# A change to a kernel

A Trainium2 kernel in Tile. Each change is traced through the code before it is run; then its result is given, and at the end why.

## The inputs

From the reference program:

~~~python
kernel_name = 'mk_xattn_ffn_d2_seqx_r4_55fe3f'
~~~

The reference program's inputs, by name, type and shape:

~~~text
x: float32 [4, 1024, 256]
ctx_1024: float32 [4, 64, 256]
mask_Bx1xSxS2_ik0: int32 [4, 1, 1024, 64]
L0_xattn_Wq: float32 [256, 256]
L0_xattn_bq: float32 [256]
L0_xattn_Wk: float32 [256, 256]
L0_xattn_bk: float32 [256]
L0_xattn_Wv: float32 [256, 256]
L0_xattn_bv: float32 [256]
L0_xattn_Wo: float32 [256, 256]
L0_xattn_bo: float32 [256]
L0_ffn_q_w: float32 [256, 256]
L0_ffn_k_w: float32 [256, 256]
L0_ffn_v_w: float32 [256, 256]
L0_ffn_out_w: float32 [256, 256]
L0_ffn_gate_w: float32 [256, 256]
L0_ffn_gate_b: float32 [256]
L0_ffn_scale_w: float32 [16, 16]
L0_ffn_n1_g: float32 [256]
L0_ffn_n1_b: float32 [256]
L0_ffn_n2_g: float32 [256]
L0_ffn_n2_b: float32 [256]
L0_ffn_moe_gate_w: float32 [256, 8]
L0_ffn_moe_gate_b: float32 [8]
L0_ffn_w1: float32 [8, 256, 512]
L0_ffn_b1: float32 [8, 512]
L0_ffn_ln_g: float32 [8, 512]
L0_ffn_ln_b: float32 [8, 512]
L0_ffn_w2: float32 [8, 512, 256]
L0_ffn_b2: float32 [8, 256]
L0_ffn_res_scale: float32 [8]
L1_xattn_Wq: float32 [256, 256]
L1_xattn_bq: float32 [256]
L1_xattn_Wk: float32 [256, 256]
L1_xattn_bk: float32 [256]
L1_xattn_Wv: float32 [256, 256]
L1_xattn_bv: float32 [256]
L1_xattn_Wo: float32 [256, 256]
L1_xattn_bo: float32 [256]
L1_ffn_Wg: float32 [8, 256]
L1_ffn_W1: float32 [8, 512, 256]
L1_ffn_W2: float32 [8, 256, 512]
L1_ffn_W3: float32 [8, 512, 256]
~~~

## The kernel

This version passes the check below. Parts that the changes do not touch are left out, as marked.

~~~python
from contextlib import ExitStack, contextmanager
import concourse.bass as bass
import concourse.tile as tile
from concourse import bass_isa, mybir
from concourse._compat import with_exitstack
from concourse.masks import make_identity
F32 = mybir.dt.float32
I32 = mybir.dt.int32
AF = mybir.ActivationFunctionType
ALU = mybir.AluOpType
AX = mybir.AxisListType
PSUM = bass.MemoryType.PSUM
DRAM = bass.MemoryType.DRAM
P = 128
B, S, D, H, HD = 4, 1024, 256, 16, 16
SK = 64
NT = B * S // P
TB = S // P
E, FF = 8, 512
NSLOT = NT + E - 1
CAP = B * S // E
EPS = 1e-5
NEG = -1e9
XS = D + 1
XW = D + E
ROWS = ["bo0", "bv0", "bo1", "bv1", "gb", "n1g", "n1b", "n2g", "n2b"]
def pipeline(bodies):
    bodies, live, done = iter(bodies), [], object()
    while True:
        body = next(bodies, None)
        if body is not None:
            live.append(body)
        if not live:
            break
        live = [g for g in live if next(g, done) is not done]
def rest(n):
    return (iter(()) for _ in range(n))
# ... lines 38 to 57 left out
):
    nc = tc.nc
    const = ctx.enter_context(tc.tile_pool(name="const", bufs=1))
    small = ctx.enter_context(tc.tile_pool(name="small", bufs=6))
    dram = ctx.enter_context(tc.tile_pool(name="dram", bufs=1, space=DRAM))
    banks = {}
    @contextmanager
    def psum(stage, **bufs):
        with ExitStack() as stack:
            for tag, n in bufs.items():
                banks[tag] = stack.enter_context(tc.tile_pool(name=f"{stage}_{tag}", bufs=n, space=PSUM))
            yield
    def new(pool, shape, tag, dt=F32, bufs=None):
        return pool.tile(shape, dt, tag=tag, name=tag, bufs=bufs)
    def two_banks():
        return new(banks["two_banks"], [P, 1024], "two_banks")
    def bank():
        return new(banks["bank"], [P, 512], "bank")
    in_order = set()
    def placed(engine, ins):
        return tc.keep_in_program_order(ins) if engine in in_order else ins
    def matmul(*args, **kw):
        return placed(nc.tensor, nc.tensor.matmul(*args, **kw))
    def transpose(*args):
        return placed(nc.tensor, nc.tensor.transpose(*args))
    def on_pool(ins):
        return placed(nc.gpsimd, ins)
    ident = new(const, [P, P], "ident")
    make_identity(nc, ident)
    ones = new(const, [P, P], "ones")
# ... lines 88 to 90 left out
    before = new(const, [P, P], "before")
# ... lines 92 to 122 left out
    xres = new(const, [P, NT, D], "xres")
# ... lines 124 to 135 left out
    next_row = new(const, [P, E], "next_row")
# ... lines 137 to 146 left out
    nc.gpsimd.memset(zeros, 0.0)
    def moments(src, mv, r):
        st = new(small, [P, 6], "bn_st")
        nc.vector.bn_stats(st, src)
        nc.vector.bn_aggr(mv, st)
        on_pool(nc.gpsimd.tensor_scalar(r, mv[:, 1:2], EPS, None, ALU.add))
        on_pool(nc.gpsimd.tensor_tensor(r, r, mhalf, ALU.pow))
    def normalise(dst, src):
        mv = new(small, [P, 2], "mv")
        r = new(small, [P, 1], "rstd")
        moments(src, mv, r)
        nc.vector.tensor_scalar(dst, src, mv[:, 0:1], r, ALU.subtract, ALU.mult)
    def transposed(pool, src, n, tag):
        ps = bank()
        for i in range(n):
            transpose(ps[:, i * P : (i + 1) * P], src[:, i * P : (i + 1) * P], ident)
        t = new(pool, [P, n, P], tag)
        nc.scalar.copy(t.rearrange("p n q -> p (n q)"), ps[:, : n * P])
        return t
    def product(ps, lhs_t, rhs, extra=None):
        n = lhs_t.shape[1]
        for c in range(n):
            matmul(ps, lhs_t[:, c, :], rhs[:, c, :], start=c == 0, stop=c == n - 1 and extra is None)
        if extra is not None:
            matmul(ps, extra[0], extra[1], start=False, stop=True)
    def gather(dst, src, idx):
        on_pool(
            nc.gpsimd.indirect_dma_start(
                out=dst, out_offset=None, in_=src[:], in_offset=bass.IndirectOffsetOnAxis(ap=idx, axis=0)
            )
        )
    def scatter(dst, idx, src, op=ALU.bypass):
        nc.gpsimd.indirect_dma_start(
            out=dst[:], out_offset=bass.IndirectOffsetOnAxis(ap=idx, axis=0), in_=src[:], in_offset=None, compute_op=op
        )
    def cross_keys(one, layer, xw, queue):
        bk = cols_sb[:, 4 * layer + 2 : 4 * layer + 4]
        w = new(one, [P, 2, 4 * D], f"xw{layer}")
        queue.dma_start(out=w, in_=xw.rearrange("(c p) n -> p c n", p=P))
        ws = [w[:, :, i * D : (i + 1) * D] for i in range(4)]
        k_t = new(one, [P, 2, B * SK], f"k_t{layer}")
        for m in range(2):
            ps = bank()
            product(ps[:, : B * SK], ws[1][:, :, m * P : (m + 1) * P], ctx_sb)
            nc.vector.tensor_scalar(k_t[:, m], ps[:, : B * SK], bk[:, m : m + 1], None, ALU.add)
        return ws, k_t
    def cross_attention(layer, ws, k_t, ahead=None, then=None):
        bq = cols_sb[:, 4 * layer : 4 * layer + 2]
        bo, bv = row[f"bo{layer}"], row[f"bv{layer}"]
        with tc.tile_pool(name=f"xb{layer}", bufs=3) as work:
            wq, _, wv, wo = ws
            def tiles_of_batches():
                for b in range(B):
# ... lines 200 to 229 left out
                    yield from (attend(b * TB + q, q, keys, vals_f, lim) for q in range(TB))
            def attend(t, q, keys, vals_f, lim):
                if ahead is not None:
                    yield from ahead(work, t)
# ... lines 234 to 307 left out
    def self_attention():
        with tc.tile_pool(name="sa1", bufs=1) as one, tc.tile_pool(name="sa2", bufs=2) as work:
            w_q, w_k, w_v, w_gate, w_out = (fw_sb[:, :, i * D : (i + 1) * D] for i in range(5))
            ROW, K1 = 32, HD + 1
            wqz = new(one, [P, 2, D + H], "wqz")
            nc.vector.tensor_copy(wqz[:, :, :D], w_q)
            sw_all = bank()
            for m in range(2):
                sw_b = new(work, [P, P], "xn")
                nc.vector.tensor_scalar(sw_b, ones, sw_col[:, m : m + 1], None, ALU.mult)
                matmul(sw_all[:, m * P : (m + 1) * P], sw_b, ident, start=True, stop=True)
            for c in range(2):
                prod = new(work, [P, D], "xn")
                nc.vector.tensor_tensor(prod, sw_all[:, :D], w_q[:, c, :], ALU.mult)
                nc.vector.tensor_reduce(wqz[:, c, D:], prod.rearrange("p (h d) -> p h d", d=HD), AX.X, ALU.add)
            gb_half = new(one, [P, 2], "gb_half")
            gb_t = bank()
            for m in range(2):
                transpose(gb_t[:, m * P : (m + 1) * P], row["gb"][:, m * P : (m + 1) * P], ident)
            nc.scalar.mul(gb_half, gb_t.rearrange("p (m q) -> p m q", q=P)[:, :2, 0], 0.5)
            k_rows = [new(one, [P, 4, S], f"k_rows{i}") for i in range(2)]
            vals_1 = [new(one, [P, TB * H * K1 + ROW], f"vals_1{i}") for i in range(2)]
            q_pad = [new(one, [P, 4, 4, ROW], f"q_pad{i}") for i in range(3)]
            for t in k_rows + vals_1:
                nc.gpsimd.memset(t, 1.0)
            for t in q_pad:
                nc.gpsimd.memset(t, 0.0)
            acc = new(banks["acc"], [P, 512], "acc")
            def batch(b):
                shapes = dict(mv=[P, TB, 2], rs=[P, TB], q=[P, TB, D])
                got = {n: new(work, s, n, bufs=3 if n in ("mv", "rs") else 2) for n, s in shapes.items()}
                v = vals_1[b % 2][:, : TB * H * K1].rearrange("p (t h d) -> p t h d", t=TB, d=K1)
                return got | dict(k=k_rows[b % 2], v=v, v_flat=vals_1[b % 2], o={})
            SWAP, PRODUCT, ROWS_OF, SHARE = 0.5, 1.25, 0.7, 0.8
            def enter(b, t, i):
                mv, rs = b["mv"][:, i], b["rs"][:, i : i + 1]
                moments(xres[:, t, :], mv, rs)
                xn = new(work, [P, D], "xn")
                nc.vector.tensor_scalar(xn, xres[:, t, :], mv[:, 0:1], rs, ALU.subtract, ALU.mult)
                yield 0
                yield 0
                xn_t = transposed(work, xn, 2, "xn_t")
                yield SWAP
                ps = bank()
                product(ps[:, : D + H], xn_t, wqz)
                sc = new(small, [P, H], "sc")
                nc.scalar.activation(sc, ps[:, D : D + H], AF.Tanh, scale=0.5)
                nc.vector.tensor_scalar(sc, sc, 0.25, 0.25, ALU.mult, ALU.add)
                nc.vector.tensor_tensor(
                    b["q"][:, i].rearrange("p (h d) -> p h d", d=HD),
                    ps[:, :D].rearrange("p (h d) -> p h d", d=HD),
                    sc.unsqueeze(2).to_broadcast([P, H, HD]),
                    ALU.mult,
                )
                yield PRODUCT
                ps = bank()
                product(ps[:, :D], xn_t, w_v)
                nc.vector.tensor_copy(b["v"][:, i, :, :HD], ps[:, :D].rearrange("p (h d) -> p h d", d=HD))
                yield PRODUCT
                ps = bank()
                for m in range(2):
                    product(ps[:, m * P : (m + 1) * P], w_k[:, :, m * P : (m + 1) * P], xn_t)
                if i % 4 == 0:
                    b["kst"] = new(work, [P, 2, 4 * P], "kst", bufs=1)
                kst, at = b["kst"], i % 4 * P
                nc.scalar.copy(kst[:, :, at : at + P], ps[:, :D].rearrange("p (m q) -> p m q", m=2))
                yield PRODUCT
                if i % 4 < 3:
                    return
                for h in range(H):
                    nc.sync.dma_start(
                        out=b["k"][h % 4 * ROW : h % 4 * ROW + HD, h // 4, (i - 3) * P : (i + 1) * P],
                        in_=kst[h % 8 * HD : (h % 8 + 1) * HD, h // 8, :],
                    )
            def rows_of(src, tag):
                ps = bank()
                for n in range(4):
                    transpose(ps[:, n * P : (n + 1) * P], src[:, n].rearrange("p j d -> p (j d)"), ident)
                t = new(work, [P, 4 * P], tag)
                nc.scalar.copy(t, ps)
                return t
            class Unit:
                def __init__(self, n, b):
                    self.b, self.half, self.g = b, n % 8 // 4, n % 4
                    self.pad = q_pad[n % 3]
                    self.es = []
                def spread(self):
                    q = self.b["q"][:, 4 * self.half : 4 * self.half + 4, 4 * HD * self.g : 4 * HD * (self.g + 1)]
                    nc.gpsimd.tensor_copy(self.pad[:, :, :, :HD], q.rearrange("p t (j d) -> p t j d", d=HD))
                    nc.gpsimd.memset(self.pad[:, :, :, HD : HD + 1], 0.0)
                    yield 0
                    yield 0
                    self.q1 = rows_of(self.pad, "q1")
                    self.part = new(small, [P, 4, 4, 2], "tops", bufs=3)
                    yield ROWS_OF
                def first(self, s, js):
                    i, half = s // 2, s % 2
                    for j in js:
                        ps = new(banks["first"], [P, 512], "first")
                        r = slice(j * ROW, (j + 1) * ROW)
                        matmul(
                            ps,
                            self.q1[r, i * P : (i + 1) * P],
                            self.b["k"][r, self.g, half * 512 : (half + 1) * 512],
                            start=True,
                            stop=True,
                        )
                        nc.vector.tensor_reduce(self.part[:, i, j, half : half + 1], ps, AX.X, ALU.max)
                def maxima(self):
                    nc.vector.tensor_reduce(self.pad[:, :, :, HD], self.part, AX.X, ALU.max, negate=True)
                    yield 0
                    self.q2 = rows_of(self.pad, "q2")
                    yield ROWS_OF
                def second(self, k, js):
                    if js[0] == 0:
                        self.es.append(new(work, [P, 4, 512], "e", bufs=3))
                    for j in js:
                        ps = bank()
                        r = slice(j * ROW, (j + 1) * ROW)
                        matmul(
                            ps, self.b["k"][r, self.g, k * P : (k + 1) * P], self.q2[r], start=True, stop=True
                        )
                        nc.scalar.activation(self.es[k][:, j], ps, AF.Exp)
                def weigh(self, k):
                    for j in range(4):
                        v = (k * H + 4 * self.g + j) * K1
                        matmul(
                            acc[j * ROW : (j + 1) * ROW],
                            self.b["v_flat"][:, v : v + ROW],
                            self.es[k][:, j],
                            start=k == 0,
                            stop=k == TB - 1,
                        )
                def done(self):
                    acc_sb = new(work, [P, 512], "acc_sb", bufs=1)
                    nc.scalar.copy(acc_sb, acc)
                    yield 0
                    ps = bank()
                    for n in range(4):
                        transpose(ps[:, n * P : (n + 1) * P], acc_sb[:, n * P : (n + 1) * P], ident)
                    ps4 = ps.rearrange("p (t j d) -> p t j d", t=4, d=ROW)
                    sums = new(small, [P, 4, 4], "sums", bufs=3)
                    nc.vector.reciprocal(sums, ps4[:, :, :, HD])
                    if self.g == 0:
                        self.b["o"][self.half] = new(work, [P, 4, D], "o", bufs=3)
                    o = self.b["o"][self.half][:, :, 4 * HD * self.g : 4 * HD * (self.g + 1)]
                    nc.vector.tensor_tensor(
                        o.rearrange("p t (j d) -> p t j d", d=HD),
                        ps4[:, :, :, :HD],
                        sums.unsqueeze(3).to_broadcast([P, 4, 4, HD]),
                        ALU.mult,
                    )
                    yield ROWS_OF
            def leave(b, t, i):
                o = b["o"][i // 4][:, i % 4]
                o_t = transposed(work, o, 2, "o_t")
                yield SWAP
                ps = bank()
                for m in range(2):
                    product(ps[:, m * P : (m + 1) * P], w_gate[:, :, m * P : (m + 1) * P], o_t)
                g_t = new(work, [P, 2, P], "g_t")
                for m in range(2):
                    nc.scalar.activation(
                        g_t[:, m], ps[:, m * P : (m + 1) * P], AF.Tanh, bias=gb_half[:, m : m + 1], scale=0.5
                    )
                nc.vector.scalar_tensor_tensor(g_t, g_t, 1.0, o_t, ALU.add, ALU.mult)
                yield PRODUCT
                src = new(work, [P, D], "src")
                nc.gpsimd.tensor_scalar(
                    src, xres[:, t, :], b["mv"][:, i, 0:1], b["rs"][:, i : i + 1], ALU.subtract, ALU.mult
                )
                ps = bank()
                product(ps[:, :D], g_t, w_out)
                nc.vector.scalar_tensor_tensor(src, ps[:, :D], 0.5, src, ALU.mult, ALU.add)
                normalise(src, src)
                xr_1 = new(work, [P, XS], "xr", bufs=8)
                xr = xr_1[:, :D]
                nc.gpsimd.tensor_tensor(xr, src, row["n1g"], ALU.mult)
                nc.gpsimd.tensor_tensor(xr, xr, row["n1b"], ALU.add)
                yield PRODUCT
                yield 0
                xr_t = transposed(work, xr, 2, "xr_t")
                yield SWAP
                ps = bank()
                product(ps[:, :E], xr_t, fw_sb[:, :, 5 * D : 5 * D + E])
                if i % 4 == 0:
                    b["lg"], b["xr"] = new(small, [P, 4, E], "lg", bufs=3), []
                b["xr"].append(xr_1)
                nc.vector.tensor_tensor(b["lg"][:, i % 4], ps[:, :E], moe_gb, ALU.add)
                yield SWAP
                if i % 4 == 3:
                    yield from route(t - 3, b["lg"], b["xr"])
# ... lines 500 to 504 left out
            def route(t, lg, xrs):
# ... lines 506 to 530 left out
                nc.vector.tensor_tensor(e, best[1], best[0], ALU.subtract)
                nc.scalar.activation(e, e, AF.Exp)
                yield 0
                ps = bank()
                n = 4 * E
                matmul(ps[:, :n], before, sel.rearrange("p t e -> p (t e)"), start=True, stop=False)
                matmul(ps[:, :n], ones, sums[:, :4].rearrange("p t e -> p (t e)"), start=False, stop=True)
                matmul(ps[:, n : n + E], ones, sums[:, 4], start=True, stop=True)
                nc.vector.tensor_scalar(wsum, e, 1.0, None, ALU.add)
                nc.vector.reciprocal(wsum, wsum)
                nc.vector.tensor_tensor(e, e, wsum, ALU.mult)
                nc.vector.tensor_tensor(wsum, wsum, e, ALU.add)
# ... lines 543 to 546 left out
                nc.vector.tensor_tensor(
                    rank,
                    ps[:, :n].rearrange("p (t e) -> p t e", e=E),
                    next_row.unsqueeze(1).to_broadcast(by_e),
                    ALU.add,
                )
                nc.vector.tensor_tensor(next_row, next_row, ps[:, n : n + E], ALU.add)
                nc.vector.tensor_tensor(rank, rank, sel, ALU.mult)
                nc.vector.tensor_reduce(place[:, t : t + 4], rank, AX.X, ALU.add)
                nc.vector.tensor_copy(place_i[:, t : t + 4], place[:, t : t + 4])
                for i, xr_1 in enumerate(xrs):
                    scatter(xs_d, place_i[:, t + i : t + i + 1], xr_1)
                yield 0
            LEAD, NU, PER = 11, 2 * 4 * B, 8 * TB
            batches = {0: batch(0)}
            units, starts = {}, {}
            def at(step, make):
                starts.setdefault(step, []).append(make)
            of_units, coming, leaving = [], [], []
            on_way = {0: [], 1: []}
            def on(step):
                spent = 0.0
                for g in list(of_units):
                    cost = next(g, None)
                    if cost is None:
                        of_units.remove(g)
                    spent += cost or 0.0
                last = step > 8 * NU + LEAD
                for i, waiting in enumerate((coming, leaving)):
                    now, first = on_way[i], True
                    for g in list(now):
                        if spent > SHARE and not last:
                            return
                        cost = next(g, None)
                        if cost is None:
                            now.remove(g)
                        spent += cost or 0.0
                    while waiting and waiting[0][0] <= step and (spent <= SHARE and len(now) < 2 or last and first):
                        now.append(waiting.pop(0)[1]())
                        spent += next(now[-1])
                        first = False
            pipeline(enter(batches[0], i, i) for i in range(TB))
            def begin(n):
                def make():
                    b = n // 8
                    if b not in batches:
                        batches[b] = batch(b)
                    units[n] = Unit(n, batches[b])
                    return units[n].spread()
                return make
            for n in range(NU):
                at(8 * n - 6, begin(n))
                at(8 * n + 8, lambda n=n: units[n].maxima())
                at(8 * n + 8 + LEAD, lambda n=n: units[n].done())
            for b in range(B):
                for i in range(TB):
                    if b:
                        def come(b=b, i=i):
                            if b not in batches:
                                batches[b] = batch(b)
                            return enter(batches[b], b * TB + i, i)
                        coming.append((PER * (b - 1) + 14, come))
                    out_at = PER * b + 8 * (i // 4 * 4 + 4) + LEAD + 3
                    leaving.append((out_at, lambda b=b, i=i: leave(batches[b], b * TB + i, i)))
            in_order.add(nc.tensor)
            for step in range(-6, 8 * NU + 80):
                n1, n2 = step // 8, (step - LEAD) // 8
                k2 = (step - LEAD) % 8
                u1, u2 = units.get(n1) if step >= 0 else None, units.get(n2) if step >= LEAD else None
                if u2:
                    u2.second(k2, (0, 1))
                if u1:
                    u1.first(step % 8, (2, 3))
                before_ = step - LEAD - 1
                if 0 <= before_ < 8 * NU:
                    units[before_ // 8].weigh(before_ % 8)
                if u2:
                    u2.second(k2, (2, 3))
                if u1:
                    u1.first(step % 8, (0, 1))
                of_units.extend(make() for make in starts.pop(step, ()))
                on(step)
            in_order.clear()
            assert not of_units and not starts and not coming and not leaving and not any(on_way.values())
    def ranks(pool, sel, tag):
        n = NT * E
        ps = bank()
        for i, tri in enumerate((before, ones)):
            matmul(ps[:, i * n : (i + 1) * n], tri, sel.rearrange("p t e -> p (t e)"), start=True, stop=True)
        sums = [new(pool, [P, NT, E], f"{tag}_sum{i}") for i in range(2)]
        nc.vector.tensor_copy(sums[0].rearrange("p t e -> p (t e)"), ps[:, n : 2 * n])
        step = 1
# ... lines 639 to 648 left out
    def routed_ffn():
        with tc.tile_pool(name="rf1", bufs=1) as one, tc.tile_pool(name="rf2", bufs=2) as work:
# ... lines 651 to 656 left out
            tiles = new(one, [P, E], "tiles")
# ... lines 658 to 747 left out
    def choosing_ffn(weights, load):
        by_e, each = [P, NT, E], [P, E]
        with tc.tile_pool(name="cf1", bufs=1) as one, tc.tile_pool(name="cf2", bufs=2) as work:
            def in_all(part):
                ps = bank()
                matmul(ps[:, :E], ones, part, start=True, stop=True)
                return ps[:, :E]
            def count(dst, limit, op):
                nc.vector.tensor_tensor(dst, score, limit.unsqueeze(1).to_broadcast(by_e), op)
                part = new(small, each, "part")
                nc.vector.tensor_reduce(part, dst.rearrange("p t e -> p e t"), AX.X, ALU.add)
                return in_all(part)
# ... lines 760 to 768 left out
            def reach(limit):
                n = new(small, [P, 1], "n_row")
                nc.vector.tensor_scalar(reached, score_f, limit.bitcast(F32), 0.0, ALU.is_ge, ALU.add, accum_out=n)
                ps = bank()
                matmul(ps[:, :1], same_e, n, start=True, stop=True)
                return ps[:, :1]
            def row_limit():
                return new(small, [P, 1], "row_limit", I32)
# ... lines 777 to 873 left out
    with psum("xa", two_banks=2, bank=4), tc.tile_pool(name="xa0", bufs=1) as xa0:
# ... lines 875 to 878 left out
    for e in range(E):
        rows_e = xs_d[e * NT * P : (e + 1) * NT * P].rearrange("(p n) d -> p n d", p=P)
        tc.keep_in_program_order(
            nc.sync.dma_start(out=rows_e, in_=zeros.unsqueeze(1).to_broadcast([P, NT, XS]))
        )
    with psum("sa", first=3, bank=4, acc=1):
        self_attention()
    ctx.enter_context(psum("rest", two_banks=2, bank=4))
    xa1 = ctx.enter_context(tc.tile_pool(name="xa1", bufs=1))
    ew = ctx.enter_context(tc.tile_pool(name="ew", bufs=3))
    keys_1 = cross_keys(xa1, 1, xw1, nc.scalar)
    def load(e, queue=nc.sync):
        tiles = []
        for src, c in ((e1, 2), (e2, 4), (e3, 2)):
            w = new(ew, [P, c, src.shape[2]], f"ew{len(tiles)}")
            queue.dma_start(out=w, in_=src[e].rearrange("(c p) n -> p c n", p=P))
            tiles.append(w)
        return tiles
    weights = {e: load(e, nc.scalar) for e in range(3)}
    routed_ffn()
    def add_ffn(work, t):
        y = new(work, [P, D], "y")
        gather(y, ys_d, pos[:, t : t + 1])
        yield
        on_pool(nc.gpsimd.tensor_tensor(xres[:, t, :], xres[:, t, :], y, ALU.add))
        yield
    def scores(work, t):
        nc.sync.dma_start(out=out[t * P : (t + 1) * P], in_=xres[:, t, :])
        xn = new(work, [P, D], "xn2")
        normalise(xn, xres[:, t, :])
        nc.sync.dma_start(out=tab_d[t * P : (t + 1) * P, :D], in_=xn)
        yield
        xn_t = transposed(work, xn, 2, "xn2_t")
        yield
        ps = bank()
        product(ps[:, :E], xn_t, fw_sb[:, :, 5 * D + E :])
        nc.vector.tensor_copy(score[:, t, :], ps[:, :E])
# ... lines 916 to 919 left out
def kernel(**inputs):
# ... lines 921 to 926 left out
    def xattn(layer, t):
        return _np.concatenate(
            [g[f"L{layer}_xattn_W{n}"].T if t else g[f"L{layer}_xattn_W{n}"] for n in "qkvo"], axis=1
        )
    def col(v):
        return v.reshape(-1, P).T
# ... lines 933 to 962 left out
    args = [
        nc.dram_tensor(k, a.shape, _mybir.dt.from_np(a.dtype), kind="ExternalInput").ap() for k, a in arrays.items()
    ]
    args.append(nc.dram_tensor("out_x", (B * S, D), F32, kind="ExternalOutput").ap())
# ... lines 967 to 971 left out
~~~

## The check

Each version is built for the chip and then run in the instruction-level simulator with its race detector on. The run must end, and the outputs must be finite and agree with the reference within bounds. A version can fail by a data race, a semaphore race, a deadlock, NaN or inf, wrong values, a read of memory that it has not written, or a refusal by the build. The simulator fills memory that was never written with NaN and refuses most reads of bytes that still belong to an earlier tile. Tile gives a tile its slot at its first write; tiles of one tag take their slots in the order in which the code first writes them, while other ready work may be reordered; a deadlock over slots is found when the kernel is built.

## Change 1, to the kernel above

~~~diff
--- before.py
+++ after.py
@@ -6,6 +6,7 @@
 from concourse.masks import make_identity
 F32 = mybir.dt.float32
 I32 = mybir.dt.int32
+F32R = mybir.dt.float32r
 AF = mybir.ActivationFunctionType
 ALU = mybir.AluOpType
 AX = mybir.AxisListType
@@ -73,6 +74,10 @@
         return new(banks["two_banks"], [P, 1024], "two_banks")
     def bank():
         return new(banks["bank"], [P, 512], "bank")
+    def side():
+        halves = banks["side_halves"]
+        halves.reverse()
+        return halves[0]
     in_order = set()
     def placed(engine, ins):
         return tc.keep_in_program_order(ins) if engine in in_order else ins
@@ -156,8 +161,8 @@
         r = new(small, [P, 1], "rstd")
         moments(src, mv, r)
         nc.vector.tensor_scalar(dst, src, mv[:, 0:1], r, ALU.subtract, ALU.mult)
-    def transposed(pool, src, n, tag):
-        ps = bank()
+    def transposed(pool, src, n, tag, room=None):
+        ps = (room or bank)()
         for i in range(n):
             transpose(ps[:, i * P : (i + 1) * P], src[:, i * P : (i + 1) * P], ident)
         t = new(pool, [P, n, P], tag)
@@ -308,126 +313,156 @@
     def self_attention():
         with tc.tile_pool(name="sa1", bufs=1) as one, tc.tile_pool(name="sa2", bufs=2) as work:
             w_q, w_k, w_v, w_gate, w_out = (fw_sb[:, :, i * D : (i + 1) * D] for i in range(5))
+            acc, shared = (new(banks[n], [P, 512], n) for n in ("acc", "side"))
+            banks["side_halves"] = [shared[:, :256], shared[:, 256:]]
             ROW, K1 = 32, HD + 1
-            wqz = new(one, [P, 2, D + H], "wqz")
-            nc.vector.tensor_copy(wqz[:, :, :D], w_q)
-            sw_all = bank()
+            wq4 = new(one, [P, 2, D], "wq4")
+            nc.vector.tensor_scalar(wq4, w_q, 0.25, None, ALU.mult)
+            wz = new(one, [P, 2, D], "wz")
+            sw_all = side()
             for m in range(2):
                 sw_b = new(work, [P, P], "xn")
                 nc.vector.tensor_scalar(sw_b, ones, sw_col[:, m : m + 1], None, ALU.mult)
                 matmul(sw_all[:, m * P : (m + 1) * P], sw_b, ident, start=True, stop=True)
             for c in range(2):
                 prod = new(work, [P, D], "xn")
-                nc.vector.tensor_tensor(prod, sw_all[:, :D], w_q[:, c, :], ALU.mult)
-                nc.vector.tensor_reduce(wqz[:, c, D:], prod.rearrange("p (h d) -> p h d", d=HD), AX.X, ALU.add)
+                nc.vector.tensor_tensor(prod, sw_all, w_q[:, c, :], ALU.mult)
+                z = new(small, [P, H], "z")
+                nc.vector.tensor_reduce(z, prod.rearrange("p (h d) -> p h d", d=HD), AX.X, ALU.add)
+                nc.vector.tensor_copy(
+                    wz[:, c].rearrange("p (h d) -> p h d", d=HD), z.unsqueeze(2).to_broadcast([P, H, HD])
+                )
             gb_half = new(one, [P, 2], "gb_half")
-            gb_t = bank()
+            gb_t = side()
             for m in range(2):
                 transpose(gb_t[:, m * P : (m + 1) * P], row["gb"][:, m * P : (m + 1) * P], ident)
             nc.scalar.mul(gb_half, gb_t.rearrange("p (m q) -> p m q", q=P)[:, :2, 0], 0.5)
-            k_rows = [new(one, [P, 4, S], f"k_rows{i}") for i in range(2)]
+            k_rows = [new(one, [P, 4, S], f"k_rows{i}", F32R) for i in range(2)]
             vals_1 = [new(one, [P, TB * H * K1 + ROW], f"vals_1{i}") for i in range(2)]
-            q_pad = [new(one, [P, 4, 4, ROW], f"q_pad{i}") for i in range(3)]
-            for t in k_rows + vals_1:
+            m_pad = new(one, [P, 4, 4, ROW], "m_pad")
+            for t in vals_1:
                 nc.gpsimd.memset(t, 1.0)
-            for t in q_pad:
-                nc.gpsimd.memset(t, 0.0)
-            acc = new(banks["acc"], [P, 512], "acc")
+            nc.gpsimd.memset(m_pad, 0.0)
+            ones_r = new(one, [P, P], "ones_r", F32R)
+            nc.vector.tensor_copy(ones_r, ones)
             def batch(b):
-                shapes = dict(mv=[P, TB, 2], rs=[P, TB], q=[P, TB, D])
-                got = {n: new(work, s, n, bufs=3 if n in ("mv", "rs") else 2) for n, s in shapes.items()}
+                shapes = dict(mv=[P, TB, 2], rs=[P, TB])
+                got = {n: new(work, s, n, bufs=3) for n, s in shapes.items()}
                 v = vals_1[b % 2][:, : TB * H * K1].rearrange("p (t h d) -> p t h d", t=TB, d=K1)
-                return got | dict(k=k_rows[b % 2], v=v, v_flat=vals_1[b % 2], o={})
-            SWAP, PRODUCT, ROWS_OF, SHARE = 0.5, 1.25, 0.7, 0.8
+                return got | dict(k=k_rows[b % 2], v=v, v_flat=vals_1[b % 2], o={}, q={}, entered=0)
+            SWAP, PRODUCT = 0.4, 1.1
+            def halves(dst, src):
+                nc.gpsimd.tensor_copy(dst[:, 0], src)
+                nc.gpsimd.tensor_tensor(dst[:, 1], src, dst[:, 0].bitcast(F32), ALU.subtract)
+            def turned(t):
+                return t.rearrange("p (m q) -> p m q", m=2)
+            def by_feature(w, xn_t):
+                ps = side()
+                for m in range(2):
+                    product(ps[:, m * P : (m + 1) * P], w[:, :, m * P : (m + 1) * P], xn_t)
+                return turned(ps)
             def enter(b, t, i):
                 mv, rs = b["mv"][:, i], b["rs"][:, i : i + 1]
                 moments(xres[:, t, :], mv, rs)
                 xn = new(work, [P, D], "xn")
-                nc.vector.tensor_scalar(xn, xres[:, t, :], mv[:, 0:1], rs, ALU.subtract, ALU.mult)
+                nc.gpsimd.tensor_scalar(xn, xres[:, t, :], mv[:, 0:1], rs, ALU.subtract, ALU.mult)
                 yield 0
                 yield 0
-                xn_t = transposed(work, xn, 2, "xn_t")
+                xn_t = transposed(work, xn, 2, "xn_t", side)
                 yield SWAP
-                ps = bank()
-                product(ps[:, : D + H], xn_t, wqz)
-                sc = new(small, [P, H], "sc")
-                nc.scalar.activation(sc, ps[:, D : D + H], AF.Tanh, scale=0.5)
-                nc.vector.tensor_scalar(sc, sc, 0.25, 0.25, ALU.mult, ALU.add)
-                nc.vector.tensor_tensor(
-                    b["q"][:, i].rearrange("p (h d) -> p h d", d=HD),
-                    ps[:, :D].rearrange("p (h d) -> p h d", d=HD),
-                    sc.unsqueeze(2).to_broadcast([P, H, HD]),
-                    ALU.mult,
-                )
+                th = new(work, [P, 2, P], "g_t")
+                nc.scalar.activation(th, by_feature(wz, xn_t), AF.Tanh, scale=0.5)
                 yield PRODUCT
-                ps = bank()
-                product(ps[:, :D], xn_t, w_v)
-                nc.vector.tensor_copy(b["v"][:, i, :, :HD], ps[:, :D].rearrange("p (h d) -> p h d", d=HD))
+                at = i % 4 * P
+                if at == 0:
+                    b["q"][i // 4] = new(work, [P, 2, 2, 4 * P], "qst", F32R, bufs=2)
+                q_f = new(work, [P, 2, P], "qk_f")
+                nc.vector.scalar_tensor_tensor(q_f, th, 1.0, by_feature(wq4, xn_t), ALU.add, ALU.mult)
+                halves(b["q"][i // 4][:, :, :, at : at + P], q_f)
                 yield PRODUCT
-                ps = bank()
-                for m in range(2):
-                    product(ps[:, m * P : (m + 1) * P], w_k[:, :, m * P : (m + 1) * P], xn_t)
-                if i % 4 == 0:
-                    b["kst"] = new(work, [P, 2, 4 * P], "kst", bufs=1)
-                kst, at = b["kst"], i % 4 * P
-                nc.scalar.copy(kst[:, :, at : at + P], ps[:, :D].rearrange("p (m q) -> p m q", m=2))
+                ps = side()
+                product(ps, xn_t, w_v)
+                nc.scalar.copy(b["v"][:, i, :, :HD], ps.rearrange("p (h d) -> p h d", d=HD))
                 yield PRODUCT
-                if i % 4 < 3:
+                if i % 2 == 0:
+                    b["kst"] = new(work, [P, 2, 2, 2 * P], "kst", F32R, bufs=1)
+                kst = b["kst"]
+                k_f = new(work, [P, 2, P], "qk_f")
+                nc.scalar.copy(k_f, by_feature(w_k, xn_t))
+                halves(kst[:, :, :, i % 2 * P : (i % 2 + 1) * P], k_f)
+                yield PRODUCT
+                b["entered"] += 1
+                if i % 2 == 0:
                     return
-                for h in range(H):
-                    nc.sync.dma_start(
-                        out=b["k"][h % 4 * ROW : h % 4 * ROW + HD, h // 4, (i - 3) * P : (i + 1) * P],
-                        in_=kst[h % 8 * HD : (h % 8 + 1) * HD, h // 8, :],
-                    )
-            def rows_of(src, tag):
-                ps = bank()
-                for n in range(4):
-                    transpose(ps[:, n * P : (n + 1) * P], src[:, n].rearrange("p j d -> p (j d)"), ident)
-                t = new(work, [P, 4 * P], tag)
-                nc.scalar.copy(t, ps)
-                return t
+                for g in range(4):
+                    for half in range(2):
+                        nc.sync.dma_start(
+                            out=b["k"].bitcast(F32)[half : P : 2, g, (i - 1) * P : (i + 1) * P],
+                            in_=kst.bitcast(F32)[g % 2 * 64 : g % 2 * 64 + 64, half, g // 2, :],
+                        )
             class Unit:
                 def __init__(self, n, b):
                     self.b, self.half, self.g = b, n % 8 // 4, n % 4
-                    self.pad = q_pad[n % 3]
-                    self.es = []
+                    self.pad = m_pad
+                    self.es, self.ps = [], {}
                 def spread(self):
-                    q = self.b["q"][:, 4 * self.half : 4 * self.half + 4, 4 * HD * self.g : 4 * HD * (self.g + 1)]
-                    nc.gpsimd.tensor_copy(self.pad[:, :, :, :HD], q.rearrange("p t (j d) -> p t j d", d=HD))
-                    nc.gpsimd.memset(self.pad[:, :, :, HD : HD + 1], 0.0)
+                    assert self.b["entered"] >= 4 * (self.half + 1)
+                    q = self.b["q"][self.half].bitcast(F32)
+                    self.q = new(work, [P, 2, 4 * P], "q_rows", F32R, bufs=4)
+                    for half in range(2):
+                        for r in range(2):
+                            nc.sync.dma_start(
+                                out=self.q.bitcast(F32)[r : P : 2, half, :],
+                                in_=q[self.g % 2 * 64 : self.g % 2 * 64 + 64, half, self.g // 2, :],
+                            )
+                    self.part = new(small, [P, 4, 4, 2], "tops", bufs=3)
                     yield 0
-                    yield 0
-                    self.q1 = rows_of(self.pad, "q1")
-                    self.part = new(small, [P, 4, 4, 2], "tops", bufs=3)
-                    yield ROWS_OF
-                def first(self, s, js):
-                    i, half = s // 2, s % 2
+                def first(self, s, js, half):
+                    assert self.b["entered"] == TB
+                    i, at = s // 2, s % 2
                     for j in js:
-                        ps = new(banks["first"], [P, 512], "first")
+                        if half == 0:
+                            self.ps[j] = new(banks["first"], [P, 512], "first")
                         r = slice(j * ROW, (j + 1) * ROW)
                         matmul(
-                            ps,
-                            self.q1[r, i * P : (i + 1) * P],
-                            self.b["k"][r, self.g, half * 512 : (half + 1) * 512],
-                            start=True,
-                            stop=True,
+                            self.ps[j],
+                            self.q[r, half, i * P : (i + 1) * P],
+                            self.b["k"][r, self.g, at * 512 : (at + 1) * 512],
+                            start=half == 0,
+                            stop=half == 1,
                         )
-                        nc.vector.tensor_reduce(self.part[:, i, j, half : half + 1], ps, AX.X, ALU.max)
+                        if half:
+                            nc.vector.tensor_reduce(self.part[:, i, j, at : at + 1], self.ps[j], AX.X, ALU.max)
                 def maxima(self):
-                    nc.vector.tensor_reduce(self.pad[:, :, :, HD], self.part, AX.X, ALU.max, negate=True)
+                    top = new(small, [P, 4, 4], "top4", bufs=2)
+                    nc.vector.tensor_reduce(top, self.part, AX.X, ALU.max, negate=True)
+                    lead = new(small, [P, 4, 4], "lead", F32R, bufs=2)
+                    nc.vector.tensor_copy(lead, top)
+                    nc.vector.tensor_copy(self.pad[:, :, :, 0], lead.bitcast(F32))
+                    nc.vector.tensor_tensor(self.pad[:, :, :, 1], top, lead.bitcast(F32), ALU.subtract)
                     yield 0
-                    self.q2 = rows_of(self.pad, "q2")
-                    yield ROWS_OF
-                def second(self, k, js):
-                    if js[0] == 0:
-                        self.es.append(new(work, [P, 4, 512], "e", bufs=3))
+                    self.m = new(work, [P, 4 * P], "m_rows", F32R)
+                    for n in range(2):
+                        ps = side()
+                        for i in range(2):
+                            src = self.pad[:, 2 * n + i].rearrange("p j d -> p (j d)")
+                            transpose(ps[:, i * P : (i + 1) * P], src, ident)
+                        nc.scalar.copy(self.m[:, 2 * n * P : 2 * (n + 1) * P], ps)
+                        yield SWAP
+                def second(self, k, js, part):
+                    if part == 0 and js[0] == 0:
+                        self.es.append(new(work, [P, 4, 512], "e"))
                     for j in js:
-                        ps = bank()
+                        if part == 0:
+                            self.ps[j, 2] = new(banks["second"], [P, 512], "second")
+                        ps = self.ps[j, 2]
                         r = slice(j * ROW, (j + 1) * ROW)
-                        matmul(
-                            ps, self.b["k"][r, self.g, k * P : (k + 1) * P], self.q2[r], start=True, stop=True
-                        )
-                        nc.scalar.activation(self.es[k][:, j], ps, AF.Exp)
+                        if part < 2:
+                            keys = self.b["k"][r, self.g, k * P : (k + 1) * P]
+                            matmul(ps, keys, self.q[r, part], start=part == 0, stop=False)
+                        else:
+                            matmul(ps, ones_r[r], self.m[r], start=False, stop=True)
+                            nc.scalar.activation(self.es[k][:, j], ps, AF.Exp)
                 def weigh(self, k):
                     for j in range(4):
                         v = (k * H + 4 * self.g + j) * K1
@@ -442,33 +477,33 @@
                     acc_sb = new(work, [P, 512], "acc_sb", bufs=1)
                     nc.scalar.copy(acc_sb, acc)
                     yield 0
-                    ps = bank()
-                    for n in range(4):
-                        transpose(ps[:, n * P : (n + 1) * P], acc_sb[:, n * P : (n + 1) * P], ident)
-                    ps4 = ps.rearrange("p (t j d) -> p t j d", t=4, d=ROW)
-                    sums = new(small, [P, 4, 4], "sums", bufs=3)
-                    nc.vector.reciprocal(sums, ps4[:, :, :, HD])
                     if self.g == 0:
-                        self.b["o"][self.half] = new(work, [P, 4, D], "o", bufs=3)
-                    o = self.b["o"][self.half][:, :, 4 * HD * self.g : 4 * HD * (self.g + 1)]
-                    nc.vector.tensor_tensor(
-                        o.rearrange("p t (j d) -> p t j d", d=HD),
-                        ps4[:, :, :, :HD],
-                        sums.unsqueeze(3).to_broadcast([P, 4, 4, HD]),
-                        ALU.mult,
-                    )
-                    yield ROWS_OF
+                        self.b["o"][self.half] = new(work, [P, 4, D], "o")
+                    for n in range(2):
+                        ps = side()
+                        for i in range(2):
+                            at = (2 * n + i) * P
+                            transpose(ps[:, i * P : (i + 1) * P], acc_sb[:, at : at + P], ident)
+                        ps4 = ps.rearrange("p (t j d) -> p t j d", t=2, d=ROW)
+                        sums = new(small, [P, 2, 4], "sums", bufs=3)
+                        nc.vector.reciprocal(sums, ps4[:, :, :, HD])
+                        o = self.b["o"][self.half][:, 2 * n : 2 * n + 2, 4 * HD * self.g : 4 * HD * (self.g + 1)]
+                        nc.vector.tensor_tensor(
+                            o.rearrange("p t (j d) -> p t j d", d=HD),
+                            ps4[:, :, :, :HD],
+                            sums.unsqueeze(3).to_broadcast([P, 2, 4, HD]),
+                            ALU.mult,
+                        )
+                        yield SWAP
             def leave(b, t, i):
                 o = b["o"][i // 4][:, i % 4]
-                o_t = transposed(work, o, 2, "o_t")
+                o_t = transposed(work, o, 2, "o_t", side)
                 yield SWAP
-                ps = bank()
-                for m in range(2):
-                    product(ps[:, m * P : (m + 1) * P], w_gate[:, :, m * P : (m + 1) * P], o_t)
+                ps = by_feature(w_gate, o_t)
                 g_t = new(work, [P, 2, P], "g_t")
                 for m in range(2):
                     nc.scalar.activation(
-                        g_t[:, m], ps[:, m * P : (m + 1) * P], AF.Tanh, bias=gb_half[:, m : m + 1], scale=0.5
+                        g_t[:, m], ps[:, m], AF.Tanh, bias=gb_half[:, m : m + 1], scale=0.5
                     )
                 nc.vector.scalar_tensor_tensor(g_t, g_t, 1.0, o_t, ALU.add, ALU.mult)
                 yield PRODUCT
@@ -476,19 +511,19 @@
                 nc.gpsimd.tensor_scalar(
                     src, xres[:, t, :], b["mv"][:, i, 0:1], b["rs"][:, i : i + 1], ALU.subtract, ALU.mult
                 )
-                ps = bank()
-                product(ps[:, :D], g_t, w_out)
-                nc.vector.scalar_tensor_tensor(src, ps[:, :D], 0.5, src, ALU.mult, ALU.add)
+                ps = side()
+                product(ps, g_t, w_out)
+                nc.vector.scalar_tensor_tensor(src, ps, 0.5, src, ALU.mult, ALU.add)
                 normalise(src, src)
-                xr_1 = new(work, [P, XS], "xr", bufs=8)
+                xr_1 = new(work, [P, XS], "xr", bufs=6)
                 xr = xr_1[:, :D]
                 nc.gpsimd.tensor_tensor(xr, src, row["n1g"], ALU.mult)
                 nc.gpsimd.tensor_tensor(xr, xr, row["n1b"], ALU.add)
                 yield PRODUCT
                 yield 0
-                xr_t = transposed(work, xr, 2, "xr_t")
+                xr_t = transposed(work, xr, 2, "xr_t", side)
                 yield SWAP
-                ps = bank()
+                ps = side()
                 product(ps[:, :E], xr_t, fw_sb[:, :, 5 * D : 5 * D + E])
                 if i % 4 == 0:
                     b["lg"], b["xr"] = new(small, [P, 4, E], "lg", bufs=3), []
@@ -531,11 +566,13 @@
                 nc.vector.tensor_tensor(e, best[1], best[0], ALU.subtract)
                 nc.scalar.activation(e, e, AF.Exp)
                 yield 0
-                ps = bank()
+                ps = side()
                 n = 4 * E
                 matmul(ps[:, :n], before, sel.rearrange("p t e -> p (t e)"), start=True, stop=False)
                 matmul(ps[:, :n], ones, sums[:, :4].rearrange("p t e -> p (t e)"), start=False, stop=True)
                 matmul(ps[:, n : n + E], ones, sums[:, 4], start=True, stop=True)
+                upto = new(small, [P, 5 * E], "upto", bufs=2)
+                nc.scalar.copy(upto, ps[:, : 5 * E])
                 nc.vector.tensor_scalar(wsum, e, 1.0, None, ALU.add)
                 nc.vector.reciprocal(wsum, wsum)
                 nc.vector.tensor_tensor(e, e, wsum, ALU.mult)
@@ -546,11 +583,11 @@
                 rank = new(small, by_e, "rank4", bufs=2)
                 nc.vector.tensor_tensor(
                     rank,
-                    ps[:, :n].rearrange("p (t e) -> p t e", e=E),
+                    upto[:, :n].rearrange("p (t e) -> p t e", e=E),
                     next_row.unsqueeze(1).to_broadcast(by_e),
                     ALU.add,
                 )
-                nc.vector.tensor_tensor(next_row, next_row, ps[:, n : n + E], ALU.add)
+                nc.vector.tensor_tensor(next_row, next_row, upto[:, n:], ALU.add)
                 nc.vector.tensor_tensor(rank, rank, sel, ALU.mult)
                 nc.vector.tensor_reduce(place[:, t : t + 4], rank, AX.X, ALU.add)
                 nc.vector.tensor_copy(place_i[:, t : t + 4], place[:, t : t + 4])
@@ -564,26 +601,29 @@
                 starts.setdefault(step, []).append(make)
             of_units, coming, leaving = [], [], []
             on_way = {0: [], 1: []}
+            RATE, ENOUGH, MOST, left = 1.3, 0.5, 1.8, [0.0]
             def on(step):
-                spent = 0.0
+                left[0] = min(left[0] + RATE, MOST)
                 for g in list(of_units):
                     cost = next(g, None)
                     if cost is None:
                         of_units.remove(g)
-                    spent += cost or 0.0
+                    left[0] -= cost or 0.0
                 last = step > 8 * NU + LEAD
                 for i, waiting in enumerate((coming, leaving)):
                     now, first = on_way[i], True
                     for g in list(now):
-                        if spent > SHARE and not last:
+                        if left[0] < ENOUGH and not last:
                             return
                         cost = next(g, None)
                         if cost is None:
                             now.remove(g)
-                        spent += cost or 0.0
-                    while waiting and waiting[0][0] <= step and (spent <= SHARE and len(now) < 2 or last and first):
+                        left[0] -= cost or 0.0
+                    while waiting and waiting[0][0] <= step and (
+                        left[0] >= ENOUGH and len(now) < 2 or last and first
+                    ):
                         now.append(waiting.pop(0)[1]())
-                        spent += next(now[-1])
+                        left[0] -= next(now[-1])
                         first = False
             pipeline(enter(batches[0], i, i) for i in range(TB))
             def begin(n):
@@ -605,7 +645,7 @@
                             if b not in batches:
                                 batches[b] = batch(b)
                             return enter(batches[b], b * TB + i, i)
-                        coming.append((PER * (b - 1) + 14, come))
+                        coming.append((PER * (b - 1) + 8, come))
                     out_at = PER * b + 8 * (i // 4 * 4 + 4) + LEAD + 3
                     leaving.append((out_at, lambda b=b, i=i: leave(batches[b], b * TB + i, i)))
             in_order.add(nc.tensor)
@@ -613,17 +653,17 @@
                 n1, n2 = step // 8, (step - LEAD) // 8
                 k2 = (step - LEAD) % 8
                 u1, u2 = units.get(n1) if step >= 0 else None, units.get(n2) if step >= LEAD else None
-                if u2:
-                    u2.second(k2, (0, 1))
-                if u1:
-                    u1.first(step % 8, (2, 3))
+                def round_(js, others):
+                    for part in range(3):
+                        if u2:
+                            u2.second(k2, js, part)
+                        if u1 and part < 2:
+                            u1.first(step % 8, others, part)
+                round_((0, 1), (2, 3))
                 before_ = step - LEAD - 1
                 if 0 <= before_ < 8 * NU:
                     units[before_ // 8].weigh(before_ % 8)
-                if u2:
-                    u2.second(k2, (2, 3))
-                if u1:
-                    u1.first(step % 8, (0, 1))
+                round_((2, 3), (0, 1))
                 of_units.extend(make() for make in starts.pop(step, ()))
                 on(step)
             in_order.clear()
@@ -881,7 +921,7 @@
         tc.keep_in_program_order(
             nc.sync.dma_start(out=rows_e, in_=zeros.unsqueeze(1).to_broadcast([P, NT, XS]))
         )
-    with psum("sa", first=3, bank=4, acc=1):
+    with psum("sa", first=3, second=3, acc=1, side=1):
         self_attention()
     ctx.enter_context(psum("rest", two_banks=2, bank=4))
     xa1 = ctx.enter_context(tc.tile_pool(name="xa1", bufs=1))
~~~

### Trace

1. The diff in order.
 - `F32R` is added. `side()` alternates two 256-column halves of one PSUM tile, and `transposed` gains `room`.
 - `wqz` becomes `wq4` and `wz`. `k_rows` becomes F32R and loses its memset; three `q_pad` become one `m_pad`; `ones_r` is new.
 - `enter` works feature-major: `g_t`, `qst` (bufs=2), `qk_f` (pool default, 2), `kst` (bufs=1).
 - `spread` fills `q_rows` (bufs=4) by DMA. `first` and `second` accumulate over two and three matmuls. `e` and `o` drop to 2 slots, `xr` to 6.
 - `done`, `leave` and `route` use `side()`; `route` copies to `upto`.
 - `on` becomes a budget (RATE 1.3, MOST 1.8); `coming` opens at 8 instead of 14. PSUM is first=3, second=3, acc=1, side=1.

2. PSUM: 3+3+1+1 = 8 banks of 2 KiB, exactly the 8 of a partition. `first` and `second` write [P,512] F32, one bank per tile. The count closes.

3. Is k fully written without its memset? `b["k"].bitcast(F32)[half : P : 2, g, ...]` for half 0 and 1 covers even and odd partitions, g covers 4 columns, pairs of i cover S. `kst[..64 rows, half, g // 2, :]` is 64 partitions by 256, matching. Partition 2d+half within a 32-row group holds the high or low part. Both sides are bitcast to F32, so the sync-queue DMA casts nothing; the Trainium skill ties casting to GpSimd only. Every byte has a writer.

4. Arithmetic. `q_rows` repeats one half on both parities, so `q[r, 0]` against k gives q_hi(k_hi+k_lo), and half 1 adds q_lo(k_hi+k_lo). `ones_r[r]` against `m` adds lead plus remainder, the other pad columns being zero. `(th+1)*0.25*q` equals the old `0.25*tanh+0.25` scale. Values agree.

5. Can one half's `start=True` spoil the other half's open group? The Trainium skill's PSUM page says `first_mm` clears the bits of the whole bank over the written quadrants. Each `product` runs its chunks without a yield, and route's two-matmul group ends before its next start. In the loop PE stays in program order; in the prologue both halves belong to one tile, where same-bank TensorE pairs keep queue order. No open group is cut.

6. Row tiles: `first` and `second` use row groups j, each j in its own bank, and a reused slot waits for its reader. `acc` uses full-K matmuls at different column tiles. No bank conflict appears.

7. Do the asserts hold? Batch b's eight `enter` bodies cost 4.8 each, 38.4 in all, starting at 64(b-1)+8, and coming goes before leaving. Net supply is about 1.1 a step, so all end near step 64(b-1)+48, before spread of unit 8b at 64b-6. The asserts hold.

8. Slot order of `qst`, two per batch, two slots. Batch 0 uses both. Batch 1's i=0 needs batch 0 half 0 released, hence spread of unit 3, which finds a fresh fourth `q_rows` slot. That resolves. Batch 1's i=4 needs batch 0 half 1 released, whose last reader is spread of unit 7 (`8*n-6` = step 50). Unit 7 is the eighth `q_rows`, so with 4 slots it needs unit 3's slot. Unit 3's `self.q` is last read by `second(7, ..., 1)`, at step 24+11+7 = 42, on PE in program order. Question: does anything on PE before step 42 depend on i=4's `qst`?

9. Budget run for batch 1. Units take 0.4 at steps ≡1,2 (from 9) and ≡4,5 (from 20) mod 8.
 - Step 8: i=0 and 1 enter at 1.8. Step 10 does both SWAPs; 11 both tanh; 12 to 14 i=0's q, v, k; 15 to 17 i=1's.
 - i=2 and 3 run from 16 to 28: i=2's k at 23, i=3's k at 27.
 - i=4 and 5 enter at 28. Step 30 transposes; 31 tanh; 32: i=4's `q_f` and the new `qst`; 33 its v; 34: its `k_f`; 35: i=5's `q_f`; 38: i=5's `k_f`.
 - i=6 and 7 enter at 39 and reach their transposes at 41. In a few places `left` is about 0.5 against ENOUGH, so rounding could shift a stage; taking the other branch shifts early stages but still puts i=5's `k_f` at 38 and i=6's transpose at 41.

10. What stalls? `halves(b["q"][1]...)` for i=4 makes the first write of the `qst` tile on gpsimd and cannot get a slot, so i=4's `q_f` is never released. i=5's `q_f` takes the other `qk_f` slot; its `halves` writes the same unplaced tile and also stalls. i=5's `k_f` at 38 then has no slot: `nc.scalar.copy(k_f, by_feature(w_k, xn_t))` cannot run, and its side half stays unread.

11. Does PE reach that half before step 42? At 41 unit 4's `maxima` calls `side()` for the other half, and i=6's `transposed` takes the unread half next. If the tracker works by bank, the maxima transpose already waits. Either way a PE instruction of `on(41)` waits for the copy, and `in_order` holds step 42's matmuls behind it. Unit 3's last `second` therefore cannot issue.

12. The cycle: `k_f` of i=5 waits for a `qk_f` slot; `halves` waits for a `qst` slot; that waits for unit 7's spread DMAs; those wait for unit 3's `q_rows`; that waits for PE step 42; PE waits at step 41 for the `k_f` copy. Reordering gpsimd, DVE, ACT or DMA work does not open it, because every edge is a slot, a data dependence or PE program order.

13. Remaining places. `e` with 2 slots: `weigh(k-1)` precedes e[k+1] on PE. `kst` with one slot: the odd body's DMAs need nothing of the next body. `side` results are all read before the next yield. Some of `route` is left out and is not judged.

14. Weighing: values, coverage and banks hold; the slot cycle in batch 1 has a margin of only one step but rests on printed counts. The forecast is a deadlock over `qst`, `q_rows` and `qk_f`, found when the kernel is built.

Verdict before the run: it deadlocks (chance of passing: 30 in 100).

### Result

The version deadlocked.

~~~text
DeadlockException: Deadlock detected!
Tile sums4_10649 (needed by I-10650, InstMemset from kernel.py::562) is waiting for a slot of tag 'sums4' (without tag= or offset=, a tile's tag is its name) of pool 'small' (bufs=2); all of that tag's slots are held by sums4_6021, sums4_9230.
Tile src_5492 (needed by I-5493, InstTensorScalarPtr from kernel.py::511) is waiting for a slot of tag 'src' (without tag= or offset=, a tile's tag is its name) of pool 'sa2' (bufs=2); all of that tag's slots are held by src_5154, src_5324.
Tile xn_t_2517 (needed by I-2518, InstTensorCopy from kernel.py::169) is waiting for a slot of tag 'xn_t' (without tag= or offset=, a tile's tag is its name) of pool 'sa2' (bufs=2); all of that tag's slots are held by xn_t_2474, xn_t_2491.
Tile xn_2552 (needed by I-2553, InstTensorScalarPtr from kernel.py::368) is waiting for a slot of tag 'xn' (without tag= or offset=, a tile's tag is its name) of pool 'sa2' (bufs=2); all of that tag's slots are held by xn_2498, xn_2524.
If the tiles on a line above must be live at the same time, raise bufs= for their tag or give some of them another tag.
  line 1007, in kernel: with _tile.TileContext(nc) as tc:
~~~

## Trying a fix

The decisive line is `xn_t_2517`; step 10's cycle is not in the message. Counting tiles and instructions from `xn_t_2474` shows the prologue: 2474 belongs to body 0, 2491 to body 1, 2517 to body 2. `pipeline` adds a body each round. Body 2 needs its `xn_t` in round 4, but body 0 reads its own until `by_feature(w_k, xn_t)` in round 6. Body 2's copy therefore leaves its side half unread, and body 0's remaining products need that bank. The `xn`, `src` and `sums4` lines likely follow. `side()` set it off, replacing four `bank()` slots. A repair must keep at most two bodies open; slots would cost SBUF. The same slip threatens `g_t`, shared by two entering and two leaving bodies, and step 8's `qst`, for which bodies 4 to 7 open too early.

~~~diff
--- before.py
+++ after.py
@@ -371,5 +371,5 @@
                 xn_t = transposed(work, xn, 2, "xn_t", side)
                 yield SWAP
-                th = new(work, [P, 2, P], "g_t")
+                th = new(work, [P, 2, P], "xn")
                 nc.scalar.activation(th, by_feature(wz, xn_t), AF.Tanh, scale=0.5)
                 yield PRODUCT
@@ -626,5 +626,6 @@
                         left[0] -= next(now[-1])
                         first = False
-            pipeline(enter(batches[0], i, i) for i in range(TB))
+            for i in range(0, TB, 2):
+                pipeline(enter(batches[0], j, j) for j in range(i, i + 2))
             def begin(n):
                 def make():
@@ -646,5 +647,5 @@
                                 batches[b] = batch(b)
                             return enter(batches[b], b * TB + i, i)
-                        coming.append((PER * (b - 1) + 8, come))
+                        coming.append((PER * (b - 1) + 8 + i // 4 * 28, come))
                     out_at = PER * b + 8 * (i // 4 * 4 + 4) + LEAD + 3
                     leaving.append((out_at, lambda b=b, i=i: leave(batches[b], b * TB + i, i)))
~~~

With pairs, body 0 has read `xn_t` for the last time before body 2 starts. A body's `th` begins after its `xn` is read, so two slots serve both and no space is added. Opening bodies 4 to 7 at 36 puts the second one's `k_f` near 46, after unit 3's last `second` at 42, and lets leaving bodies free `o` earlier. A hand count ends entering near 58, before the assert at 64. Margins of a few steps and left-out `route` yields remain the risk. Chance of passing: 66 in 100.

The patched version passed the check.

The run confirms that the patched version builds and passes in the simulator; it was not run on a chip. The patch cures the fault, giving up the prologue's overlap beyond two bodies and the early opening of bodies 4 to 7. The `g_t` and opening hunks were never tested alone, so those two dangers are unproven. "A repair must keep at most two bodies open" is false: by the printed code enough `xn_t` slots would also break the cycle.

## Why change 1 failed

The deciding rule is in the code: `side()` reuses the halves of one tile in code order, so a half whose reading copy waits for a slot holds up every later product on it and, since the order between two engines is kept by bank, on the other half too. Even with order kept by half the cycle closes: body 0's k product follows body 2's tanh product on the other half, and that product needs the waiting copy. The work that such a copy waits for must not itself depend on one of those later products.

In the kernel before the change, `bank` had four slots and body 0's k product came in round 5, ahead of any product that reads body 2's `xn_t`, so it found a bank while body 2's copy waited.

On a chip. The build stops while the instructions are being ordered, so no program exists and nothing reaches a chip.

The trace in hindsight. The outcome was foretold, but by a wrong cause. Step 14 decided it with "a deadlock over `qst`, `q_rows` and `qk_f`", while the cycle that stopped the build is in batch 0's prologue.

Step 13 closed `side` with "all read before the next yield". That is true of code order, but the reading copy needs an `xn_t` slot. Step 5 mentions the prologue only for accumulation bits, and its two `xn_t` slots were never counted.

The budget run of step 9 recounts correctly through step 17. The batch 1 cycle of steps 8 to 12 is neither confirmed nor refuted: the prologue's cycle came first, and the patched version opens bodies 4 to 7 later, so no run reached the schedule that step 9 counts.

To carry over. When rotating PSUM tiles become hand-alternated halves of one tile, run the software-pipelined prologue too: check that the copy emptying each half can get its destination slot before the later product, on either half, that would free that slot.
